# Two attention layers and an int8-weight feed-forward layer on one core

A Trainium2 kernel in raw Bass, and a series of changes to it. Each change is traced through the code, then its result is given.

The kernel normalizes the input and runs 16-head attention in `project_a`, `attend_a` and `gather_a`, a feed-forward layer with 8-bit weights in `ffn`, and attention over 128-token windows plus 32 picked keys in `pick_b` and `windows_b`. Each phase gives each engine that it uses its own instruction stream, and explicit semaphores order them. In `attend_a` the loop runs over head groups `i` and batches `par`: the sync queue loads stacked operands, the tensor engine makes scores and weighted sums, and the scalar engine exponentiates between them. In `windows_b` the tensor engine fills PSUM banks 4 and 5 in turn and the scalar engine empties them; `t_ready` counts the fills and `t_taken` the empties. Credits of `TC` = 7 placed on both counts at the start let the first projection use the same numbering as the steady loop.

## The inputs

The reference program's inputs, by name, type and shape:

~~~text
L0_attn_a_x: float32 [2, 1024, 128]
L0_attn_a_W: float32 [384, 128]
L0_attn_a_b: float32 [384]
L0_attn_b_norm_w: float32 [128]
L0_attn_b_w_q: float32 [128, 1024]
L0_attn_b_w_k: float32 [128, 1024]
L0_attn_b_w_v: float32 [128, 1024]
L0_attn_b_w_out: float32 [1024, 128]
L0_attn_b_scorer_w: float32 [128, 1]
L0_attn_b_scorer_b: float32 [1]
L0_ffn_weight_q: int8 [128, 128]
L0_ffn_weight_scale: float32 [128]
L0_ffn_bias: float32 [128]
~~~

## The kernel

This version passes the check below. Parts that the changes do not touch are left out, as marked.

~~~python
from contextlib import ExitStack
import concourse.bass as bass
from concourse import mybir
F32 = mybir.dt.float32
BF16 = mybir.dt.bfloat16
I8 = mybir.dt.int8
U32 = mybir.dt.uint32
ALU = mybir.AluOpType
ACT = mybir.ActivationFunctionType
X = mybir.AxisListType.X
P = 128
BATCH, SEQ, DIM = 2, 1024, 128
TILES = SEQ // P
NT = BATCH * TILES
BANK = 512
HEADS_A, HD_A = 16, 8
QUAD = 4
GROUPS = HEADS_A // QUAD
PARTS = 3
ROWS = PARTS * PARTS * HD_A
MROWS = ROWS + PARTS
BIG = -1.0e30
MAGIC = 1.5 * 2.0 ** 23
HEADS_B, HD_B = 16, 64
PAIRS = HEADS_B // 2
PICKED = 32
KEYS = P + PICKED
MAX_UNITS = []
# ... lines 29 to 31 left out
MAX_SLOTS = len(MAX_UNITS) + 1
PROB_GROUPS = []
# ... lines 34 to 38 left out
PROB_UNITS = []
for _g, (_c, _j, _lo, _w, _n) in enumerate(PROB_GROUPS):
    PROB_UNITS += [(_g, h, _n) for h in range(0, QUAD, _n)]
NG, NU = len(PROB_GROUPS), len(PROB_UNITS)
DIAG = [_j * P >= BANK * _c for _c, _j, *_ in PROB_GROUPS]
UNITS_OF = [[u for u, x in enumerate(PROB_UNITS) if x[0] == g] for g in range(NG)]
MASKED = [u for u, x in enumerate(PROB_UNITS) if DIAG[x[0]]]
PROB_SLOTS = NU // 2
SCORE_BANKS = 3
# ... lines 48 to 52 left out
def make_identity(pool, tile, made):
    pool.memset(tile[:], 0.0).then_inc(made, 1)
    pool.wait_ge(made, 1)
    pool.affine_select(out=tile[:], in_=tile[:], compare_op=ALU.not_equal, fill=1.0, base=0,
                       pattern=[[-1, P]], channel_multiplier=1).then_inc(made, 1)
def over(ap, shape):
    return ap.to_broadcast(shape)
class Chain:
# ... lines 61 to 66 left out
def build(nc, x, w, b, norm_w, w_q, w_k, w_v, w_out, scorer_w, scorer_b, ffn_w, ffn_s, ffn_b, out):
    xv = x.rearrange("b (t p) c -> p b t c", p=P)
    q_dram = nc.dram_tensor("q_dram", [PARTS, P, BATCH, SEQ], BF16, kind="Internal").ap()
    k_dram = nc.dram_tensor("k_dram", [PARTS, PARTS, P, BATCH, SEQ], BF16, kind="Internal").ap()
    v_dram = nc.dram_tensor("v_dram", [BATCH, GROUPS, P, TILES * QUAD * 32], F32, kind="Internal").ap()
    o_dram = nc.dram_tensor("o_dram", [BATCH, GROUPS, P, SEQ], F32, kind="Internal").ap()
    with ExitStack() as whole:
        def keep(name, shape, dt):
            return whole.enter_context(nc.sbuf_tensor(name, shape, dt))
        PS = whole.enter_context(nc.psum_tensor("PS", [P, 8, BANK], F32))
# ... lines 77 to 86 left out
def project_a(nc, PS, xs, ident, identb, causal, xv, w, b, q_dram, k_dram, v_dram):
    with ExitStack() as ctx:
        def sb(name, shape, dt):
            return ctx.enter_context(nc.sbuf_tensor(name, shape, dt))
        def sem(name):
            return ctx.enter_context(nc.semaphore(name))
# ... lines 93 to 119 left out
        def _(sp):
            for i in range(BATCH):
                sp.dma_start(xs[:, i], xv[:, i]).then_inc(x_in[i], 16)
            sp.dma_start(wsb[:], w.rearrange("(r p) c -> p r c", p=P)).then_inc(w_in, 16)
            for r in range(2):
                sp.dma_start(bcol[:, r:r + 1], b[P * r:P * (r + 1)].rearrange("(h d) -> d h", d=HD_A)[:, :, None],
                             allow_slow_non_contiguous=True).then_inc(w_in, 16)
            sp.dma_start(bvrow[:], over(b[2 * P:3 * P][None], [P, P])).then_inc(w_in, 16)
            for i in range(BATCH):
                sp.wait_ge(hi_made[0], 2 * (i + 1))
                sp.wait_ge(lo_made[0], i + 1)
                sp.dma_start(q_dram[:, :, i].rearrange("c p t -> p c t"), parts[:, 0, :, i]).then_inc(parts_out, 16)
                sp.wait_ge(hi_made[1], 2 * (i + 1))
                sp.wait_ge(lo_made[1], i + 1)
                for a in range(PARTS):
                    sp.dma_start(k_dram[a, :, :, i].rearrange("c p t -> p c t"),
                                 over(parts[:, 1, a, i][:, None], [P, PARTS, SEQ])).then_inc(parts_out, 16)
                sp.wait_ge(v_taken, TILES * (i + 1))
                sp.dma_start(v_dram[i].rearrange("g p n -> p g n"),
                             va[:, i].rearrange("p g j h d -> p g (j h d)")).then_inc(v_out, 16)
            sp.wait_ge(parts_out, 16 * 8)
            sp.wait_ge(v_out, 32)
        @block.gpsimd
        def _(pool):
            make_identity(pool, ident, id_made)
            make_identity(pool, identb, idb_made)
            pool.memset(causal[:], 0.0).then_inc(causal_made, 1)
            pool.wait_ge(causal_made, 1)
            pool.affine_select(out=causal[:], in_=causal[:], compare_op=ALU.is_ge, fill=BIG, base=0,
                               pattern=[[-1, P]], channel_multiplier=1).then_inc(causal_made, 1)
            pool.memset(va[:], 0.0).then_inc(va_made, 1)
            pool.wait_ge(va_made, 1)
            pool.memset(va[:, :, :, :, :, HD_A:HD_A + 1], 1.0).then_inc(va_made, 1)
            for i in range(BATCH):
                pool.wait_ge(hi_made[1], 2 * i + 1)
                pool.tensor_tensor(rest[:, 1, i], qk[:, 1, i], parts[:, 1, 0, i], ALU.subtract).then_inc(rest_made[1], 1)
                pool.wait_ge(rest_made[1], i + 1)
                pool.wait_ge(hi_made[1], 2 * i + 2)
                pool.tensor_tensor(parts[:, 1, 2, i], rest[:, 1, i], parts[:, 1, 1, i], ALU.subtract).then_inc(lo_made[1], 1)
# ... lines 159 to 185 left out
        def _(act):
            act.wait_ge(wT_ready, 1)
            for r in range(2):
                act.activation(wT[:, r].rearrange("p (d h) -> p d h", d=HD_A),
                               PS[:, 0, P * r:P * (r + 1)].rearrange("p (h d) -> p d h", d=HD_A), ACT.Copy).then_inc(wT_copied, 1)
            act.activation(wT[:, 2], PS[:, 0, 2 * P:3 * P], ACT.Copy).then_inc(wT_copied, 1)
            act.wait_ge(w_in, 64)
            for i in range(BATCH):
                layer_norm_act(act, xc[:, i], sq[:, i], st[:, 2, i], i, centred, squared, varied, rooted)
            for i in range(BATCH):
                for k in range(2):
                    act.wait_ge(hT_ready, 2 * i + k + 1)
                    act.activation(hT[:, i, BANK * k:BANK * (k + 1)], PS[:, 1 + 2 * i + k, :], ACT.Copy).then_inc(hT_copied, 1)
            for i in range(BATCH):
                for k in range(2):
# ... lines 201 to 203 left out
                for side, taken in ((1, k_taken), (0, q_taken)):
                    act.wait_ge(taken, 2 * (i + 1))
                    act.activation(parts[:, side, 0, i], qk[:, side, i], ACT.Copy).then_inc(hi_made[side], 1)
                for side in (1, 0):
                    act.wait_ge(rest_made[side], i + 1)
                    act.activation(parts[:, side, 1, i], rest[:, side, i], ACT.Copy).then_inc(hi_made[side], 1)
        @block.tensor
        def _(pe):
            pe.wait_ge(w_in, 64)
            pe.wait_ge(id_made, 2)
            for r in range(3):
# ... lines 215 to 223 left out
            for i in range(BATCH):
                for k in range(2):
# ... lines 226 to 235 left out
                    mm.then_inc(v_ready, 1)
def layer_norm(dve, chain, src, xc, sq, dst, st, i, centred, squared, varied, rooted, normed):
    chain(dve.tensor_reduce(st[0], src, X, ALU.add))
    chain(dve.tensor_scalar(st[1], st[0], 1.0 / DIM, None, ALU.mult))
    dve.tensor_tensor(xc, src, over(st[1][:, :, None], [P, TILES, DIM]), ALU.subtract).then_inc(centred, 1)
    dve.wait_ge(squared, i + 1)
    chain(dve.tensor_reduce(st[3], sq, X, ALU.add))
    dve.tensor_scalar(st[2], st[3], 1.0 / DIM, 1e-5, ALU.mult, ALU.add).then_inc(varied, 1)
    dve.wait_ge(rooted, i + 1)
    chain(dve.reciprocal(st[0], st[2]))
    dve.tensor_tensor(dst, xc, over(st[0][:, :, None], [P, TILES, DIM]), ALU.mult).then_inc(normed, 1)
def layer_norm_act(act, xc, sq, var, i, centred, squared, varied, rooted):
    act.wait_ge(centred, i + 1)
# ... lines 249 to 251 left out
def attend_a(nc, PS, ident, identb, causal, q_dram, k_dram, v_dram, o_dram):
    with ExitStack() as ctx:
        def sb(name, shape, dt):
            return ctx.enter_context(nc.sbuf_tensor(name, shape, dt))
        def sem(name):
            return ctx.enter_context(nc.semaphore(name))
# ... lines 258 to 279 left out
        CREDIT = SCORE_BANKS
        MCREDIT = 2
        LOADS = (PARTS + 1) * 16
# ... lines 283 to 293 left out
        def _(sp):
            load_stacks(sp, 0, 0, q1, k1, max_loaded[0])
            sp.wait_ge(ones_made, 1)
            load_stacks(sp, 0, 0, q2, k2, prob_loaded[0])
            load_v(sp, 0, 0)
            load_stacks(sp, 0, 1, q1, k1, max_loaded[1])
            def step(i, par, more_max, more_prob):
                q = i * 2 + par
                sp.wait_ge(parts_ready, q + 1)
                if par == 0:
                    sp.wait_ge(summed, i * (2 * NG))
                for h in range(QUAD):
                    n = PARTS * TILES
                    sp.dma_start(q2[ROWS:MROWS, par, h], nT[n * h:n * (h + 1), par]).then_inc(rows_loaded[par], 16)
                if more_max:
                    sp.wait_ge(max_scored, q * MAX_SLOTS + MAX_SLOTS)
                    sp.sem_inc(sp_met, 1)
                    load_stacks(sp, i + 1, par, q1, k1, max_loaded[par])
                if more_prob:
                    sp.wait_ge(summed, q * NG)
                    sp.sem_inc(sp_met, 1)
                    load_stacks(sp, i + par, 1 - par, q2, k2, prob_loaded[1 - par])
                    load_v(sp, i + par, 1 - par)
                for c in range(2):
                    sp.wait_ge(o_copied, q * 2 + c + 1)
                    sp.sem_inc(sp_met, 1)
                    sp.dma_start(o_dram[par, bass.ds(i, 1), :, BANK * c:BANK * (c + 1)].rearrange("g p n -> p (g n)"),
                                 ob[:, c]).then_inc(o_out[c], 16)
# ... lines 322 to 329 left out
        def _(pool):
            pool.memset(k2[64:96], 1.0).then_inc(ones_made, 1)
            zero = pool.to_reg(0.0)
            def step(i, par):
                for n, u in enumerate(MASKED):
                    g, h0, nh = PROB_UNITS[u]
                    w = PROB_GROUPS[g][3]
                    s = (NU * par + u) % PROB_SLOTS
                    pool.wait_ge(exped, i * (2 * NU) + NU * par + u + 1 + CREDIT)
                    pool.sem_inc(pool_met, 1)
                    v = probs[:, s, 0:nh * w].rearrange("p (h w) -> p h w", h=nh)[:, :, 0:P]
                    pool.affine_select(out=v, in_=v, compare_op=ALU.is_ge, fill=zero, base=0,
                                       pattern=[[0, nh], [1, P]], channel_multiplier=-1).then_inc(masked, 1)
            with pool.Fori(0, GROUPS - 1) as i:
                step(i, 0)
                step(i, 1)
            step(GROUPS - 1, 0)
            step(GROUPS - 1, 1)
        @block.vector
        def _(dve):
            dve.sem_inc(max_drained, MCREDIT)
            def maxima(i, par):
                q = i * 2 + par
                for k, (t, h0, nh) in enumerate(MAX_UNITS):
# ... lines 354 to 361 left out
                    dve.wait_ge(max_scored, q * MAX_SLOTS + k + 1)
                    dve.tensor_reduce(neg[:, par, h0:h0 + nh, t], src, X, ALU.max, negate=True).then_inc(max_drained, 1)
                dve.wait_ge(max_drained, q * MAX_SLOTS + MAX_SLOTS - 1 + MCREDIT)
                np_ = nparts[:, par]
# ... lines 366 to 368 left out
                dve.wait_ge(neg_chain, q * 4 + 2)
                dve.tensor_copy(np_[:, :, 1], nrest[:, par]).then_inc(neg_chain, 1)
                dve.wait_ge(neg_chain, q * 4 + 3)
                dve.tensor_tensor(np_[:, :, 2], nrest[:, par], np_[:, :, 1], ALU.subtract).then_inc(neg_chain, 1)
                s = (MAX_SLOTS * par + MAX_SLOTS - 1) % 2
                dve.wait_ge(max_scored, q * MAX_SLOTS + MAX_SLOTS)
                if par == 0:
                    dve.wait_ge(rows_loaded[0], i * 64)
                else:
                    dve.wait_ge(rows_loaded[1], i * 64)
                dve.tensor_copy(nT[:, par], PS[0:96, 2 * s, 0:P // 2].bitcast(BF16)).then_inc(parts_ready, 1)
                dve.wait_ge(parts_ready, q + 1)
                dve.sem_inc(max_drained, 1)
            maxima(0, 0)
            with dve.Fori(0, GROUPS - 1) as i:
                maxima(i, 1)
# ... lines 385 to 387 left out
        def _(act):
            act.sem_inc(exped, CREDIT)
            def step(i, par):
                q = i * 2 + par
                for u, (g, h0, nh) in enumerate(PROB_UNITS):
                    w = PROB_GROUPS[g][3]
                    at = NU * par + u
                    if at >= PROB_SLOTS:
                        act.wait_ge(summed, i * (2 * NG) + NG * ((at - PROB_SLOTS) // NU) + PROB_UNITS[(at - PROB_SLOTS) % NU][0] + 1)
                    else:
                        act.wait_ge(summed, i * (2 * NG))
                    act.wait_ge(scored, i * (2 * NU) + at + 1)
                    act.activation(probs[:, at % PROB_SLOTS, 0:nh * w], PS[:, 4 + at % SCORE_BANKS, 0:nh * w],
                                   ACT.Exp).then_inc(exped, 1)
                    if u == UNITS_OF[4][3]:
                        copy_out(i, par, 0)
                copy_out(i, par, 1)
            def copy_out(i, par, c):
                q = i * 2 + par
                act.wait_ge(o_out[c], q * 16)
                act.wait_ge(summed, q * NG + (4 if c == 0 else NG))
                act.activation(ob[:, c], PS[:, 7, :], ACT.Copy).then_inc(o_copied, 1)
            with act.Fori(0, GROUPS - 1) as i:
                step(i, 0)
# ... lines 412 to 415 left out
        def _(pe):
# ... lines 417 to 443 left out
            def score(i, par, u):
# ... lines 445 to 447 left out
                if u == 0:
                    pe.wait_ge(prob_loaded[par], (i + 1) * (LOADS + 16))
                    pe.wait_ge(rows_loaded[par], (i + 1) * 64)
                pe.wait_ge(exped, i * (2 * NU) + last_in_bank(at) + 1 + CREDIT)
                for n in range(nh):
                    mm = pe.matmul(PS[:, 4 + at % SCORE_BANKS, n * w:(n + 1) * w], k2[0:MROWS, par, h0 + n, P * j:P * (j + 1)],
                                   q2[0:MROWS, par, h0 + n, lo:lo + w], start=True, stop=True)
                mm.then_inc(scored, 1)
            def weigh(i, par, g):
# ... lines 457 to 461 left out
                else:
                    pe.wait_ge(exped, q * NU + last + 1 + CREDIT)
                if j == 0:
                    pe.wait_ge(o_copied, q * 2 + c)
                for h in range(QUAD):
                    u = UNITS_OF[g][h // per]
                    s = (NU * par + u) % PROB_SLOTS
                    mm = pe.matmul(PS[32 * h:32 * (h + 1), 7, lo - BANK * c:BANK], vb[:, par, j, h],
                                   probs[:, s, (h % per) * w:(h % per + 1) * w], start=j == 0, stop=j == 4 * c + 3)
                mm.then_inc(summed, 1)
            def step(i, par, ahead):
                i1, par1 = (i, 1) if par == 0 else (i + 1, 0)
                todo = list(range(MAX_SLOTS)) if ahead else []
                share = len(todo) / (NG + 1)
                taken = 0
                for g in range(NG + 1):
                    while todo and taken < share * (g + 1):
                        maximum(i1, par1, todo.pop(0))
                        taken += 1
                    if g < NG:
                        for u in UNITS_OF[g]:
                            score(i, par, u)
                    if g:
                        weigh(i, par, g - 1)
# ... lines 486 to 492 left out
def gather_a(nc, PS, xs, ident, o_dram):
    with ExitStack() as ctx:
        def sb(name, shape, dt):
            return ctx.enter_context(nc.sbuf_tensor(name, shape, dt))
        def sem(name):
            return ctx.enter_context(nc.semaphore(name))
# ... lines 499 to 505 left out
        def _(sp):
            for i in range(BATCH):
                sp.dma_start(oT[:, i], o_dram[i].rearrange("g p n -> p g n")).then_inc(o_in[i], 16)
        @block.tensor
        def _(pe):
            for i in range(BATCH):
                pe.wait_ge(o_in[i], 16)
                for t in range(TILES):
                    n = i * TILES + t
                    if n >= 8:
                        pe.wait_ge(scaled, n - 7)
                    for g in range(GROUPS):
                        mm = pe.transpose(PS[:, n % 8, P * g:P * (g + 1)], oT[:, i, g, P * t:P * (t + 1)], ident[:])
                    mm.then_inc(turned, 1)
        @block.vector
        def _(dve):
            for n in range(NT):
                bank = PS[:, n % 8, :].rearrange("p (h d) -> p h d", d=32)
                dve.wait_ge(turned, n + 1)
                dve.reciprocal(inv[:, n], bank[:, :, HD_A]).then_inc(inverted, 1)
                dve.wait_ge(inverted, n + 1)
                dve.tensor_tensor(y[:, n // TILES, n % TILES].rearrange("p (h d) -> p h d", d=HD_A), bank[:, :, 0:HD_A],
                                  over(inv[:, n, :, None], [P, HEADS_A, HD_A]), ALU.mult).then_inc(scaled, 1)
        @block.gpsimd
        def _(pool):
            for n in range(NT):
                pool.wait_ge(scaled, n + 1)
                i, t = n // TILES, n % TILES
                pool.tensor_tensor(xs[:, i, t], xs[:, i, t], y[:, i, t], ALU.add).then_inc(added, 1)
def ffn(nc, PS, xs, identb, wq, ws, wb, out):
    with ExitStack() as ctx:
        def sb(name, shape, dt):
            return ctx.enter_context(nc.sbuf_tensor(name + ("_2" if out is not None else "_1"), shape, dt))
        def sem(name):
            return ctx.enter_context(nc.semaphore(name + ("_2" if out is not None else "_1")))
        shape = [P, BATCH, TILES, DIM]
        w8 = sb("w8", [P, P], I8)
        wbf = sb("wbf", [P, P], BF16)
        wqT = sb("wqT", [P, P], BF16)
        wsrow = sb("wsrow", [P, P], F32)
        brow = sb("brow", [P, P], F32)
        xc, sq, xn = sb("fxc", shape, F32), sb("fsq", shape, F32), sb("fxn", shape, F32)
        st = sb("fst", [P, 4, BATCH, TILES], F32)
# ... lines 549 to 556 left out
        divided, clipped, rounded = sem("divided"), sem("clipped"), sem("rounded")
        turned, copied, multiplied, rescaled = sem("fturned"), sem("fcopied"), sem("multiplied"), sem("rescaled")
        biased, weighted, added, stored = sem("biased"), sem("weighted"), sem("fadded"), sem("fstored")
        block = ctx.enter_context(nc.Block())
        @block.sync
        def _(sp):
            sp.dma_start(w8[:], wq).then_inc(w_in, 16)
            sp.dma_start(wsrow[:], over(ws[None], [P, P])).then_inc(w_in, 16)
            sp.dma_start(brow[:], over(wb[None], [P, P])).then_inc(w_in, 16)
            if out is not None:
                for i in range(BATCH):
                    sp.wait_ge(added, i + 1)
                    sp.dma_start(out[:, i], xs[:, i]).then_inc(stored, 16)
                sp.wait_ge(stored, 16 * BATCH)
        @block.vector
        def _(dve):
            chain = Chain(dve, dve_chain)
            for i in range(BATCH):
                layer_norm(dve, chain, xs[:, i], xc[:, i], sq[:, i], xn[:, i], [st[:, k, i] for k in range(4)],
                           i, centred, squared, varied, rooted, normed)
                dve.wait_ge(normed, i + 1)
                chain(dve.tensor_reduce(amax[:, 0, i], xn[:, i], X, ALU.max, apply_absolute_value=True))
                chain(dve.tensor_scalar(amax[:, 2, i], amax[:, 0, i], 1e-6, 1.0 / 127.0, ALU.max, ALU.mult))
                chain(dve.reciprocal(amax[:, 3, i], amax[:, 2, i]))
                dve.tensor_tensor(xc[:, i], xn[:, i], over(amax[:, 3, i, :, None], [P, TILES, DIM]), ALU.mult).then_inc(divided, 1)
                dve.wait_ge(clipped, i + 1)
                dve.tensor_scalar(xq[:, i], xc[:, i], MAGIC, MAGIC, ALU.add, ALU.subtract).then_inc(rounded, 1)
            for i in range(BATCH):
                dve.wait_ge(w_in, 48)
                dve.wait_ge(rescaled, TILES * (i + 1))
                dve.tensor_tensor(xn[:, i], acc[:, i], over(wsrow[:, None], [P, TILES, P]), ALU.mult).then_inc(weighted, 1)
                dve.wait_ge(weighted, i + 1)
                dve.wait_ge(biased, i + 1)
                dve.tensor_tensor(xs[:, i], xs[:, i], xn[:, i], ALU.add).then_inc(added, 1)
        @block.gpsimd
        def _(pool):
            for i in range(BATCH):
                pool.wait_ge(divided, i + 1)
                pool.tensor_scalar(xc[:, i], xc[:, i], 127.0, -128.0, ALU.min, ALU.max).then_inc(clipped, 1)
            for i in range(BATCH):
                pool.wait_ge(w_in, 48)
                pool.tensor_tensor(xs[:, i], xs[:, i], over(brow[:, None], [P, TILES, P]), ALU.add).then_inc(biased, 1)
        @block.scalar
        def _(act):
            act.wait_ge(w_in, 48)
            act.activation(wbf[:], w8[:], ACT.Copy).then_inc(w_cast, 1)
            for i in range(BATCH):
                layer_norm_act(act, xc[:, i], sq[:, i], st[:, 2, i], i, centred, squared, varied, rooted)
                if i == 0:
                    act.wait_ge(w_turned, 1)
                    act.activation(wqT[:], PS[:, 6, 0:P // 2].bitcast(BF16), ACT.Copy).then_inc(w_copied, 1)
            for i in range(BATCH):
                act.wait_ge(turned, i + 1)
                act.activation(xqT[:, i], PS[:, i].bitcast(BF16), ACT.Copy).then_inc(copied, 1)
                for t in range(TILES):
                    if t % 4 == 0:
                        act.wait_ge(multiplied, 2 * i + t // 4 + 1)
                    act.activation(acc[:, i, t], PS[:, 2 + 2 * i + t // 4, P * (t % 4):P * (t % 4 + 1)], ACT.Copy,
                                   scale=amax[:, 2, i, t:t + 1]).then_inc(rescaled, 1)
        @block.tensor
        def _(pe):
            pe.wait_ge(w_cast, 1)
            pe.transpose(PS[:, 6, 0:P // 2].bitcast(BF16), wbf[:], identb[:]).then_inc(w_turned, 1)
            for i in range(BATCH):
                pe.wait_ge(rounded, i + 1)
                for t in range(TILES):
                    mm = pe.transpose(PS[:, i, P // 2 * t:P // 2 * (t + 1)].bitcast(BF16), xq[:, i, t], identb[:])
                mm.then_inc(turned, 1)
            pe.wait_ge(w_copied, 1)
            for i in range(BATCH):
                pe.wait_ge(copied, i + 1)
                for t in range(TILES):
                    mm = pe.matmul(PS[:, 2 + 2 * i + t // 4, P * (t % 4):P * (t % 4 + 1)], xqT[:, i, P * t:P * (t + 1)], wqT[:],
                                   start=True, stop=True)
                    if t % 4 == 3:
                        mm.then_inc(multiplied, 1)
def attend_b(nc, PS, xs, ident, identb, causal, norm_w, w_q, w_k, w_v, w_out, scorer_w, scorer_b):
    with ExitStack() as ctx:
        def sb(name, shape, dt):
            return ctx.enter_context(nc.sbuf_tensor(name, shape, dt))
# ... lines 637 to 646 left out
def pick_b(nc, PS, xs, ident, causal, norm_w, w_q, w_k, w_v, w_out, scorer_w, scorer_b, wq, wk, wv, wo, hT, masks, kT, vg):
    with ExitStack() as ctx:
        def sb(name, shape, dt):
            return ctx.enter_context(nc.sbuf_tensor(name, shape, dt))
        def sem(name):
            return ctx.enter_context(nc.semaphore(name))
# ... lines 653 to 682 left out
        def _(sp):
            sp.dma_start(nw[:], norm_w[:, None], allow_slow_non_contiguous=True).then_inc(s_in, 16)
            sp.dma_start(scb[:], over(scorer_b[None], [BATCH, 1]), allow_slow_non_contiguous=True).then_inc(s_in, 16)
            sp.wait_ge(scw_zeroed, 1)
            for i in range(BATCH):
                sp.dma_start(scw[:, i, i:i + 1], scorer_w, allow_slow_non_contiguous=True).then_inc(s_in, 16)
            for dst, src in ((wk, w_k), (wv, w_v), (wq, w_q)):
                sp.dma_start(dst[:], src).then_inc(w_in, 16)
            sp.dma_start(wo[:], w_out.rearrange("(r p) n -> p r n", p=P)).then_inc(w_in, 16)
            sp.wait_ge(w_in, 64)
        @block.gpsimd
        def _(pool):
            pool.memset(scw[:], 0.0).then_inc(scw_zeroed, 1)
            pool.memset(vg[:], 0.0).then_inc(vg_zeroed, 1)
            pool.iota(token[:], [[P, TILES]], base=0, channel_multiplier=1, allow_small_or_imprecise_dtypes=True).then_inc(consts, 1)
            pool.memset(rows[:], 0.0).then_inc(consts, 1)
            pool.wait_ge(consts, 2)
            pool.affine_select(out=rows[:], in_=rows[:], compare_op=ALU.not_equal, fill=1.0, base=0,
                               pattern=[[-1, BATCH], [0, P]], channel_multiplier=1).then_inc(consts, 1)
            for i in range(BATCH):
                pool.tensor_copy(masks[:, i, :, 0:P], over(causal[:, None], [P, TILES, P])).then_inc(causal_copied, 1)
            for i in range(BATCH):
                pool.wait_ge(normed, i + 1)
                pool.tensor_tensor(xs[:, i], xs[:, i], xn[:, i], ALU.add).then_inc(summed, 1)
        @block.vector
        def _(dve):
# ... lines 709 to 743 left out
            for r in range(4):
                dve.memset(vg[32 * r:32 * (r + 1), :, :, r, HD_B:HD_B + 1], 1.0).then_inc(vg_copied, 1)
            for i in range(BATCH):
                dve.wait_ge(vg_ready, i + 1)
                for r in range(4):
                    src = PS[32 * r:32 * (r + 1), 2 + 2 * i:4 + 2 * i, :].rearrange("p b n -> p (b n)").rearrange(
                        "p (g r d) -> p g r d", g=HEADS_B // 4, r=4)[:, :, r]
                    dve.tensor_copy(vg[32 * r:32 * (r + 1), i, :, r, 0:HD_B], src).then_inc(vg_copied, 1)
        @block.scalar
        def _(act):
            for i in range(BATCH):
                layer_norm_act(act, xc[:, i], sq[:, i], st[:, 2, i], i, centred, squared, varied, rooted)
                act.wait_ge(normed, i + 1)
                act.activation(sq[:, i], xn[:, i], ACT.Square).then_inc(squared2, 1)
                act.wait_ge(varied2, i + 1)
                act.activation(st2[:, 2, i], st2[:, 2, i], ACT.Sqrt).then_inc(rooted2, 1)
            act.wait_ge(s_in, 64)
            for i in range(BATCH):
                for k in range(2):
                    act.wait_ge(turned, 2 * i + k + 1)
                    act.activation(hT[:, i, BANK * k:BANK * (k + 1)], PS[:, 2 * i + k, :], ACT.Copy, scale=nw[:, 0:1]).then_inc(copied, 1)
            for i in range(BATCH):
                act.wait_ge(gathered, i + 1)
                act.activation(hg[:, i], over(PS[:, 7, PICKED * i:PICKED * (i + 1)][:, None], [P, 4, PICKED]), ACT.Copy,
                               scale=nw[:, 0:1]).then_inc(hg_copied, 1)
        @block.tensor
        def _(pe):
# ... lines 771 to 793 left out
            pe.wait_ge(hg_copied, BATCH)
            pe.wait_ge(w_in, 64)
            for r in range(PAIRS):
                mm = pe.matmul(PS[:, 0, BATCH * PICKED * r:BATCH * PICKED * (r + 1)], wk[:, P * r:P * (r + 1)], hg[:, :, 0], start=True, stop=True)
# ... lines 798 to 805 left out
def windows_b(nc, PS, xs, ident, identb, wq, wk, wv, wo, hT, masks, kT, vg):
    with ExitStack() as ctx:
        def sb(name, shape, dt):
            return ctx.enter_context(nc.sbuf_tensor(name, shape, dt))
        def sem(name):
            return ctx.enter_context(nc.semaphore(name))
# ... lines 812 to 831 left out
        UNITS = [(0, 6), (6, 6), (12, 4)]
        T = {"q0": 0, "q1": 1, "k0": 2, "k1": 3, "v0": 4, "v1": 5, "pg": 6, "p0": 7, "p1": 8, "p2": 9, "p3": 10, "o0": 11, "o1": 12}
        NTI = len(T)
        NO = 5
        OC = 1
        TC = NTI - 6
        def t_index(i, par, name, first=False):
            n = (i * 2 + par) * NTI + T[name] + (TC if first else 0)
            if T[name] < 6:
                return n
            return n + (NTI - 6 if isinstance(i, int) and (i, par) == (TILES - 1, 1) else NTI)
        def t_bank(par, name, first=False):
            return 4 + t_index(0, par, name, first) % 2
        @block.sync
        def _(sp):
            def load(i, par):
                sp.dma_start(hw[:, par], hT[:, par, bass.ds(i * P, P)]).then_inc(h_in[par], 16)
                sp.dma_start(mw[:, par], masks[:, par, bass.ds(i, 1)].rearrange("p o k -> p (o k)")).then_inc(m_in[par], 16)
            load(0, 0)
            load(0, 1)
            def step(i):
                for par in range(2):
                    sp.wait_ge(t_ready, (i * 2 + par + 1) * NTI)
                    sp.wait_ge(s_ready, (i * 2 + par) * 3 + 3)
                    sp.sem_inc(sp_met, 1)
                    load(i + 1, par)
            with sp.Fori(0, TILES - 1) as i:
                step(i)
        @block.gpsimd
        def _(pool):
            pool.memset(vw[:, :, :, HD_B:HD_B + 1], 1.0).then_inc(v_ones, 1)
        @block.vector
        def _(dve):
            dve.sem_inc(o_taken, OC)
            def softmax(i, par, u):
                n = (i * 2 + par) * 3 + u
                h0, nh = UNITS[u]
                s = 2 * ((3 * par + u) % 2)
                per = nh // 2
                full = PS[:, s:s + 2, 0:KEYS * per].rearrange("p b (h k) -> p b h k", h=per)
                mx = nmax[:, par, h0:h0 + nh].rearrange("p (h b) -> p b h", b=2)
                dve.wait_ge(s_ready, n + 1)
                dve.tensor_reduce(mx, full, X, ALU.max).then_inc(s_maxed, 1)
                if u == 0:
                    dve.wait_ge(t_ready, (i * 2 + par) * NTI)
                dve.wait_ge(s_maxed, n + 1)
                for b in range(2):
                    ins = dve.tensor_tensor(pr[:, par, h0 + b:h0 + nh:2], full[:, b], over(mx[:, b][:, :, None], [P, per, KEYS]),
                                            ALU.subtract)
                ins.then_inc(s_taken, 1)
            def values(i, par, g):
                n = i * 2 + par
                bank = PS[:, 6 + (NO * par + g) % 2, 0:4 * (HD_B + 1)].rearrange("p (h d) -> p h d", h=4)
                dve.wait_ge(o_ready, n * NO + g + 1)
                dve.reciprocal(inv[:, par, 4 * g:4 * g + 4], bank[:, :, HD_B]).then_inc(o_inv, 1)
                if g == 0:
                    dve.wait_ge(t_ready, n * NTI + NTI)
                dve.wait_ge(o_inv, n * 4 + g + 1)
                dve.tensor_tensor(o[:, 4 * g:4 * g + 4], bank[:, :, 0:HD_B], over(inv[:, par, 4 * g:4 * g + 4, None], [P, 4, HD_B]),
                                  ALU.mult).then_inc(o_taken, 1)
# ... lines 892 to 896 left out
            def step(i, par, ahead):
                i1, par1 = (i, 1) if par == 0 else (i + 1, 0)
                for g in range(4):
                    values(i, par, g)
                if ahead:
                    softmax(i1, par1, 0)
                    softmax(i1, par1, 1)
                output(i, par)
                if ahead:
                    softmax(i1, par1, 2)
# ... lines 907 to 909 left out
                step(i, 0, True)
                step(i, 1, True)
            step(TILES - 1, 0, True)
            step(TILES - 1, 1, False)
        @block.scalar
        def _(act):
            act.sem_inc(t_taken, TC)
            def take(i, par, name, first=False):
                n = i * 2 + par
                bank = PS[:, t_bank(par, name, first), :]
                four = bank.rearrange("p (r t) -> p r t", r=4)
                act.wait_ge(t_ready, t_index(i, par, name, first) + 1)
                k = int(name[-1]) if name != "pg" else 0
                if name[0] == "q":
                    if k == 0:
                        act.wait_ge(s_ready, n * 3)
                    ins = act.activation(qT[:, par, 4 * k:4 * k + 4], four, ACT.Copy, scale=float(HD_B) ** -0.5)
                elif name[0] == "k":
# ... lines 928 to 935 left out
                else:
                    ins = act.activation(oT[:, 4 * k:4 * k + 4], four, ACT.Copy)
                ins.then_inc(t_taken, 1)
            def exponential(i, par, u):
                n = (i * 2 + par) * 3 + u
                h0, nh = UNITS[u]
                act.wait_ge(s_taken, n + 1)
                v = pr[:, par, h0:h0 + nh, 0:P]
                act.activation(v, v, ACT.Exp).then_inc(exped, 1)
                if u == 2:
                    act.activation(prg[:, par], pr[:, par, :, P:KEYS], ACT.Exp).then_inc(exped, 1)
            def step(i, par, ahead):
                i1, par1 = (i, 1) if par == 0 else (i + 1, 0)
                if ahead:
                    for name in ("q0", "q1", "k0", "k1", "v0", "v1"):
                        take(i1, par1, name)
                for name in ("pg", "p0", "p1", "p2", "p3"):
                    take(i, par, name)
                if ahead:
                    exponential(i1, par1, 0)
                    exponential(i1, par1, 1)
                take(i, par, "o0")
                take(i, par, "o1")
                if ahead:
                    exponential(i1, par1, 2)
            for name in ("q0", "q1", "k0", "k1", "v0", "v1"):
                take(0, 0, name, first=True)
            for u in range(3):
                exponential(0, 0, u)
            with act.Fori(0, TILES - 1) as i:
                step(i, 0, True)
                step(i, 1, True)
            step(TILES - 1, 0, True)
            step(TILES - 1, 1, False)
        @block.tensor
        def _(pe):
            pe.sem_inc(t_ready, TC)
            def item(i, par, name, first=False):
                pe.wait_ge(t_taken, t_index(i, par, name, first) - 1)
                return PS[:, t_bank(par, name, first), :]
            def project(i, par, first=False):
                pe.wait_ge(h_in[par], (i + 1) * 16)
                for name, w in (("q", wq), ("k", wk)):
                    for k in range(2):
                        bank = item(i, par, f"{name}{k}", first)
                        for r in range(4):
                            c = P * (4 * k + r)
                            mm = pe.matmul(bank[:, P * r:P * (r + 1)], w[:, c:c + P], hw[:, par], start=True, stop=True)
                        mm.then_inc(t_ready, 1)
                for k in range(2):
                    bank = item(i, par, f"v{k}", first)
                    pe.matmul(bank, hw[:, par], wv[:, BANK * k:BANK * (k + 1)], start=True, stop=True).then_inc(t_ready, 1)
            def scores(i, par, u, first=False, free=False):
                n = (i * 2 + par) * 3 + u
                h0, nh = UNITS[u]
                s = 2 * ((3 * par + u) % 2)
                if u == 0:
                    pe.wait_ge(t_taken, t_index(i, par, "k1", first) + 1)
                    pe.wait_ge(m_in[par], (i + 1) * 16)
                if not free:
                    pe.wait_ge(s_taken, n - 1)
                per = nh // 2
                for k in range(per):
                    for b in range(2):
                        lo = HD_B * b
                        pe.matmul(PS[:, s + b, KEYS * k:KEYS * (k + 1)], qT[lo:lo + HD_B, par, h0 // 2 + k],
                                  kT[lo:lo + HD_B, par, h0 // 2 + k], start=k == 0, stop=False, skip_group_check=True)
                for b in range(2):
                    mm = pe.matmul(PS[:, s + b, 0:KEYS * per], identb[:], over(mw[:, par][:, None], [P, per, KEYS]),
                                   start=False, stop=True, skip_group_check=True)
                mm.then_inc(s_ready, 1)
            def turn_probs(i, par, name):
                bank = item(i, par, name)
                if name == "pg":
                    pe.wait_ge(exped, (i * 2 + par) * 4 + 4)
                for r in range(4):
                    if name == "pg":
# ... lines 1013 to 1015 left out
                    mm = pe.transpose(bank[:, P * r:P * (r + 1)], src, ident[:])
                mm.then_inc(t_ready, 1)
            def weigh(i, par, g):
                n = i * 2 + par
                bank = PS[:, 6 + (NO * par + g) % 2, 0:4 * (HD_B + 1)]
                pe.wait_ge(o_taken, n * NO + g - 1 + OC)
                pe.wait_ge(t_taken, t_index(i, par, f"p{g}") + 1)
                pe.matmul(bank, pgT[:, g], vg[:, par, g].rearrange("p h d -> p (h d)"), start=True, stop=False, skip_group_check=True)
                for r in range(4):
# ... lines 1025 to 1028 left out
            def turn_values(i, par, k):
# ... lines 1030 to 1032 left out
                for r in range(4):
                    e = 2 * (4 * k + r)
                    mm = pe.transpose(bank[:, P * r:P * (r + 1)], o[:, e:e + 2].rearrange("p h d -> p (h d)"), ident[:])
                mm.then_inc(t_ready, 1)
            def output(i, par):
                n = i * 2 + par
                pe.wait_ge(t_taken, t_index(i, par, "o1") + 1)
                bank = PS[:, 6 + (NO * par + 4) % 2, 0:DIM]
                pe.wait_ge(o_taken, n * NO + 4 - 1 + OC)
# ... lines 1042 to 1044 left out
            def step(i, par, ahead):
                i1, par1 = (i, 1) if par == 0 else (i + 1, 0)
                if ahead:
                    project(i1, par1)
                turn_probs(i, par, "pg")
                turn_probs(i, par, "p0")
                turn_probs(i, par, "p1")
                weigh(i, par, 0)
                turn_probs(i, par, "p2")
                weigh(i, par, 1)
                turn_probs(i, par, "p3")
                weigh(i, par, 2)
                weigh(i, par, 3)
                if ahead:
                    scores(i1, par1, 0)
                    scores(i1, par1, 1)
                turn_values(i, par, 0)
                turn_values(i, par, 1)
                output(i, par)
                if ahead:
                    scores(i1, par1, 2)
            pe.wait_ge(v_ones, 1)
            project(0, 0, first=True)
            for u in range(3):
                scores(0, 0, u, first=True, free=u < 2)
            with pe.Fori(0, TILES - 1) as i:
                step(i, 0, True)
                step(i, 1, True)
            step(TILES - 1, 0, True)
            step(TILES - 1, 1, False)
_INS = ["L0_attn_a_x", "L0_attn_a_W", "L0_attn_a_b", "L0_attn_b_norm_w", "L0_attn_b_w_q", "L0_attn_b_w_k", "L0_attn_b_w_v",
        "L0_attn_b_w_out", "L0_attn_b_scorer_w", "L0_attn_b_scorer_b", "L0_ffn_weight_q", "L0_ffn_weight_scale",
        "L0_ffn_bias"]
def kernel(**inputs):
    import numpy as _np
    import concourse.bacc as _bacc
    from concourse import mybir as _mybir
    from concourse.bass_utils import run_bass_kernel_spmd as _run
    nc = _bacc.Bacc("TRN2", target_bir_lowering=False, num_devices=1)
    arrays, args = {}, []
    for name in _INS:
        a = _np.ascontiguousarray(inputs[name])
        arrays[f"in_{name}_dram"] = a
        args.append(nc.dram_tensor(f"in_{name}_dram", a.shape, _mybir.dt.from_np(a.dtype), kind="ExternalInput").ap())
    args.append(nc.dram_tensor("out_dram", (BATCH, SEQ, DIM), F32, kind="ExternalOutput").ap())
    build(nc, *args)
    return _run(nc, [arrays], core_ids=[0]).results[0]["out_dram"]
~~~

## The check

Each version is built for the chip and then run in the instruction-level simulator with its race detector on. The run must end, and the outputs must be finite and agree with the reference within bounds. A version can fail by a data race (a PSUM bank conflict among them), a semaphore race, a deadlock, NaN or inf, wrong values, a read of memory that it has not written, or a refusal by the build. The simulator fills memory that was never written with NaN and refuses most reads of bytes that still belong to an earlier tile.

## Change 1, to the kernel above

~~~diff
--- before.py
+++ after.py
@@ -3,7 +3,7 @@
 from concourse import mybir
 F32 = mybir.dt.float32
 BF16 = mybir.dt.bfloat16
-I8 = mybir.dt.int8
+I32 = mybir.dt.int32
 U32 = mybir.dt.uint32
 ALU = mybir.AluOpType
 ACT = mybir.ActivationFunctionType
@@ -300,8 +300,6 @@
             def step(i, par, more_max, more_prob):
                 q = i * 2 + par
                 sp.wait_ge(parts_ready, q + 1)
-                if par == 0:
-                    sp.wait_ge(summed, i * (2 * NG))
                 for h in range(QUAD):
                     n = PARTS * TILES
                     sp.dma_start(q2[ROWS:MROWS, par, h], nT[n * h:n * (h + 1), par]).then_inc(rows_loaded[par], 16)
@@ -372,10 +370,7 @@
                 dve.tensor_tensor(np_[:, :, 2], nrest[:, par], np_[:, :, 1], ALU.subtract).then_inc(neg_chain, 1)
                 s = (MAX_SLOTS * par + MAX_SLOTS - 1) % 2
                 dve.wait_ge(max_scored, q * MAX_SLOTS + MAX_SLOTS)
-                if par == 0:
-                    dve.wait_ge(rows_loaded[0], i * 64)
-                else:
-                    dve.wait_ge(rows_loaded[1], i * 64)
+                dve.wait_ge(rows_loaded[par], i * 64)
                 dve.tensor_copy(nT[:, par], PS[0:96, 2 * s, 0:P // 2].bitcast(BF16)).then_inc(parts_ready, 1)
                 dve.wait_ge(parts_ready, q + 1)
                 dve.sem_inc(max_drained, 1)
@@ -539,7 +534,7 @@
         def sem(name):
             return ctx.enter_context(nc.semaphore(name + ("_2" if out is not None else "_1")))
         shape = [P, BATCH, TILES, DIM]
-        w8 = sb("w8", [P, P], I8)
+        w64 = sb("w64", [P, P, 2], I32)
         wbf = sb("wbf", [P, P], BF16)
         wqT = sb("wqT", [P, P], BF16)
         wsrow = sb("wsrow", [P, P], F32)
@@ -560,7 +555,7 @@
         block = ctx.enter_context(nc.Block())
         @block.sync
         def _(sp):
-            sp.dma_start(w8[:], wq).then_inc(w_in, 16)
+            sp.dma_start(w64[:].rearrange("p c w -> p (c w)"), wq.bitcast(I32)).then_inc(w_in, 16)
             sp.dma_start(wsrow[:], over(ws[None], [P, P])).then_inc(w_in, 16)
             sp.dma_start(brow[:], over(wb[None], [P, P])).then_inc(w_in, 16)
             if out is not None:
@@ -599,7 +594,7 @@
         @block.scalar
         def _(act):
             act.wait_ge(w_in, 48)
-            act.activation(wbf[:], w8[:], ACT.Copy).then_inc(w_cast, 1)
+            act.activation(wbf[:], w64[:, :, 0], ACT.Copy).then_inc(w_cast, 1)
             for i in range(BATCH):
                 layer_norm_act(act, xc[:, i], sq[:, i], st[:, 2, i], i, centred, squared, varied, rooted)
                 if i == 0:
@@ -1084,6 +1079,8 @@
     arrays, args = {}, []
     for name in _INS:
         a = _np.ascontiguousarray(inputs[name])
+        if a.dtype.kind in "iu":
+            a = a.astype(_np.int64)
         arrays[f"in_{name}_dram"] = a
         args.append(nc.dram_tensor(f"in_{name}_dram", a.shape, _mybir.dt.from_np(a.dtype), kind="ExternalInput").ap())
     args.append(nc.dram_tensor("out_dram", (BATCH, SEQ, DIM), F32, kind="ExternalOutput").ap())
~~~

The change loads the FFN weights as 64-bit integers viewed as I32 pairs, casts integer inputs on the host, drops the sync queue's `summed` wait in `attend_a`, and merges two `rows_loaded` waits. Two things are to be checked: whether every `score` read of `q2[ROWS:MROWS, 0]` finishes before the next rows land there, and whether `w64[:, :, 0]` holds each weight's full value.

For i ≥ 1 the last reader of `q2[ROWS:MROWS, 0]` is `score(i - 1, 0, u)`. The sync queue's preceding step has q = 2i − 1 and ends with `sp.wait_ge(o_copied, q * 2 + c + 1)`, which is 4i at c = 1. `copy_out` adds two per q, so 4i needs `copy_out(i - 1, 1, 1)`, which waits for `summed` ≥ q·NG + NG = 2i·NG, exactly the removed threshold. `weigh` raises `summed` behind those scores, and the Trainium skill (TensorE: Matmul & The Clock Gate) says matmuls complete in program order. The reads are over before the rows are issued; at i = 0 there are none. `rows_loaded[par]` names the same two semaphores.

The sync queue copied `wq` into the I8 tile `w8`, and a DMA from that queue cannot cast, so the weights lie in −128..127. As int64, 128 × 8 = 1024 bytes per partition fill the 128 × 2 I32 words of `w64`, low word first, with equal dtypes on both sides. The high word is only sign extension, so `w64[:, :, 0]` is the full value, exact in BF16.

Verdict: it passes the check.

Result: the version passed the check.

## Change 2, on top of change 1

~~~diff
--- before.py
+++ after.py
@@ -300,6 +300,8 @@
             def step(i, par, more_max, more_prob):
                 q = i * 2 + par
                 sp.wait_ge(parts_ready, q + 1)
+                if par == 0:
+                    sp.wait_ge(summed, i * (2 * NG))
                 for h in range(QUAD):
                     n = PARTS * TILES
                     sp.dma_start(q2[ROWS:MROWS, par, h], nT[n * h:n * (h + 1), par]).then_inc(rows_loaded[par], 16)
@@ -370,7 +372,10 @@
                 dve.tensor_tensor(np_[:, :, 2], nrest[:, par], np_[:, :, 1], ALU.subtract).then_inc(neg_chain, 1)
                 s = (MAX_SLOTS * par + MAX_SLOTS - 1) % 2
                 dve.wait_ge(max_scored, q * MAX_SLOTS + MAX_SLOTS)
-                dve.wait_ge(rows_loaded[par], i * 64)
+                if par == 0:
+                    dve.wait_ge(rows_loaded[0], i * 64)
+                else:
+                    dve.wait_ge(rows_loaded[1], i * 64)
                 dve.tensor_copy(nT[:, par], PS[0:96, 2 * s, 0:P // 2].bitcast(BF16)).then_inc(parts_ready, 1)
                 dve.wait_ge(parts_ready, q + 1)
                 dve.sem_inc(max_drained, 1)
@@ -847,6 +852,7 @@
             def step(i):
                 for par in range(2):
                     sp.wait_ge(t_ready, (i * 2 + par + 1) * NTI)
+                    sp.sem_inc(sp_met, 1)
                     sp.wait_ge(s_ready, (i * 2 + par) * 3 + 3)
                     sp.sem_inc(sp_met, 1)
                     load(i + 1, par)
~~~

The change puts back the sync queue's `summed` wait for `par == 0` in `attend_a`, splits the `rows_loaded` wait into two branches, and adds an `sp_met` increment in `windows_b`. Two things are to be checked: whether `summed` can reach `i * (2 * NG)` without needing the rows held behind that wait, and whether any wait on `sp_met` agrees with two increments per `load`.

The rows behind the restored wait feed `score(i, 0, u)`, which needs `rows_loaded[0]` ≥ (i + 1) * 64. `summed` rises by NG per (i, par), so i * (2 * NG) needs the weighs through (i − 1, 1). In the tensor engine's `step`, each `score` and `weigh` carries that step's own (i, par); only `maximum` runs ahead. Those weighs use rows issued by earlier sync steps. The sync queue has also just passed `o_copied` ≥ 4i at the end of `step(i - 1, 1)`, and `copy_out(i - 1, 1, 1)` itself waited for `summed` ≥ 2i·NG. The wait is already met on arrival and closes no circle. The two branches name the semaphores that `rows_loaded[par]` named in the version it starts from.

`sp_met` gains a second increment per `load`, 28 over 7 trips, which cannot delay a `wait_ge`. `load` keeps both waits before it: `t_ready` counts `project`, and `s_ready` counts `scores`, the readers of `hw` and `mw`. The new data is announced by `h_in[par]` and `m_in[par]`. No part of that handoff rests on `sp_met`.

Verdict: it passes the check.

Result: the version passed the check.

## Change 3, to the kernel above

~~~diff
--- before.py
+++ after.py
@@ -990,17 +990,17 @@
                 h0, nh = UNITS[u]
                 s = 2 * ((3 * par + u) % 2)
                 if u == 0:
-                    pe.wait_ge(t_taken, t_index(i, par, "k1", first) + 1)
+                    pe.wait_ge(t_taken, t_index(i, par, "k1") + 1)
                     pe.wait_ge(m_in[par], (i + 1) * 16)
-                if not free:
+                if not first:
                     pe.wait_ge(s_taken, n - 1)
                 per = nh // 2
-                for k in range(per):
-                    for b in range(2):
-                        lo = HD_B * b
-                        pe.matmul(PS[:, s + b, KEYS * k:KEYS * (k + 1)], qT[lo:lo + HD_B, par, h0 // 2 + k],
-                                  kT[lo:lo + HD_B, par, h0 // 2 + k], start=k == 0, stop=False, skip_group_check=True)
                 for b in range(2):
+                    for k in range(per):
+                        h = h0 + per * b + k
+                        rr, lo = h // 2, HD_B * (h % 2)
+                        pe.matmul(PS[:, s + b, KEYS * k:KEYS * (k + 1)], qT[lo:lo + HD_B, par, rr], kT[lo:lo + HD_B, par, rr],
+                                  start=k == 0, stop=False, skip_group_check=True)
                     mm = pe.matmul(PS[:, s + b, 0:KEYS * per], identb[:], over(mw[:, par][:, None], [P, per, KEYS]),
                                    start=False, stop=True, skip_group_check=True)
                 mm.then_inc(s_ready, 1)
@@ -1065,8 +1065,9 @@
                     scores(i1, par1, 2)
             pe.wait_ge(v_ones, 1)
             project(0, 0, first=True)
+            pe.sem_inc(t_ready, NTI - 6)
             for u in range(3):
-                scores(0, 0, u, first=True, free=u < 2)
+                scores(0, 0, u, first=u < 2)
             with pe.Fori(0, TILES - 1) as i:
                 step(i, 0, True)
                 step(i, 1, True)
~~~

The change makes `scores` place contiguous heads in each bank, alters its `t_taken` and `s_taken` waits, and adds a `t_ready` increment of `NTI - 6` after the first `project`. Two things are to be checked: whether the head order in `PS` matches the one `softmax` writes to `pr`, and whether `t_ready` counts agree with every `t_index` wait.

Unit 0 has h0 = 0 and `per` = 3, so `scores` now puts heads 0, 1, 2 in bank `s` through `h = h0 + per * b + k`. `softmax` still writes that bank to `pr[:, par, h0 + b:h0 + nh:2]`, which is heads 0, 2, 4. The probabilities land under wrong heads, a fault that only the final comparison of outputs meets.

`t_ready` starts at `TC` = 7 and the first `project` adds six, reaching 13; the new `pe.sem_inc(t_ready, NTI - 6)` adds 7 more. The `v1` item waits for `t_taken` ≥ 11, which orders the increments through `k1`, up to 11. The sequencer increment waits only for dispatch, as the Trainium skill (PSUM — Partial Sum Buffer) states, so 11 + 7 = 18 is possible with `v0` and `v1` in flight. The sync queue's `t_ready` ≥ 13 can thus be met either way: a semaphore race during the run. `s_ready` ≥ 3 still protects `hw` there, but `take(0, 1, "q0")` needs 14, finds 20, and on a chip can read bank 5 before its matmul.

Verdict: it fails with a semaphore race.

Result: the version failed with a semaphore race.

~~~text
SemaphoreRace: SP (I-5328) waits for semaphore $216 t_ready >= 13, which can be met by PE (I-4465) (incremented it to 7), PE (I-4472) (incremented it to 8), PE (I-4477) (incremented it to 9), PE (I-4482) (incremented it to 10), PE (I-4487) (incremented it to 11), PE (I-4489) (incremented it to 12), PE (I-4491) (incremented it to 13) and also by PE (I-4465) (incremented it to 7), PE (I-4472) (incremented it to 8), PE (I-4477) (incremented it to 9), PE (I-4482) (incremented it to 10), PE (I-4487) (incremented it to 11), PE (I-4492) (incremented it to 20): on hardware the wait may pass after either.
~~~

## Change 4, to the kernel above

~~~diff
--- before.py
+++ after.py
@@ -851,7 +851,7 @@
             load(0, 1)
             def step(i):
                 for par in range(2):
-                    sp.wait_ge(t_ready, (i * 2 + par + 1) * NTI)
+                    sp.wait_ge(t_ready, t_index(i, par, "v1") + 1)
                     sp.wait_ge(s_ready, (i * 2 + par) * 3 + 3)
                     sp.sem_inc(sp_met, 1)
                     load(i + 1, par)
@@ -867,16 +867,22 @@
                 n = (i * 2 + par) * 3 + u
                 h0, nh = UNITS[u]
                 s = 2 * ((3 * par + u) % 2)
+                if nh == 6:
+                    src = PS[:, s:s + 2, 0:3 * KEYS].rearrange("p b (h k) -> p b h k", h=3)
+                    parts = [(src[:, b], h0 + 3 * b, 3) for b in range(2)]
+                    full, cut = src, lambda a: a.rearrange("p (b h) k -> p b h k", b=2)
+                else:
+                    full = PS[:, s:s + 2, 0:2 * KEYS].rearrange("p b (h k) -> p b h k", h=2)
+                b = 2
                 per = nh // 2
-                full = PS[:, s:s + 2, 0:KEYS * per].rearrange("p b (h k) -> p b h k", h=per)
-                mx = nmax[:, par, h0:h0 + nh].rearrange("p (h b) -> p b h", b=2)
                 dve.wait_ge(s_ready, n + 1)
-                dve.tensor_reduce(mx, full, X, ALU.max).then_inc(s_maxed, 1)
+                dve.tensor_reduce(nmax[:, par, h0:h0 + nh].rearrange("p (b h) -> p b h", b=b), full, X, ALU.max).then_inc(s_maxed, 1)
                 if u == 0:
                     dve.wait_ge(t_ready, (i * 2 + par) * NTI)
                 dve.wait_ge(s_maxed, n + 1)
-                for b in range(2):
-                    ins = dve.tensor_tensor(pr[:, par, h0 + b:h0 + nh:2], full[:, b], over(mx[:, b][:, :, None], [P, per, KEYS]),
+                for k in range(b):
+                    hs = h0 + per * k
+                    ins = dve.tensor_tensor(pr[:, par, hs:hs + per], full[:, k], over(nmax[:, par, hs:hs + per, None], [P, per, KEYS]),
                                             ALU.subtract)
                 ins.then_inc(s_taken, 1)
             def values(i, par, g):
@@ -913,12 +919,11 @@
             step(TILES - 1, 1, False)
         @block.scalar
         def _(act):
-            act.sem_inc(t_taken, TC)
-            def take(i, par, name, first=False):
+            def take(i, par, name):
                 n = i * 2 + par
-                bank = PS[:, t_bank(par, name, first), :]
+                bank = PS[:, t_bank(par, name), :]
                 four = bank.rearrange("p (r t) -> p r t", r=4)
-                act.wait_ge(t_ready, t_index(i, par, name, first) + 1)
+                act.wait_ge(t_ready, t_index(i, par, name) + 1)
                 k = int(name[-1]) if name != "pg" else 0
                 if name[0] == "q":
                     if k == 0:
@@ -959,7 +964,8 @@
                 if ahead:
                     exponential(i1, par1, 2)
             for name in ("q0", "q1", "k0", "k1", "v0", "v1"):
-                take(0, 0, name, first=True)
+                take(0, 0, name)
+            act.sem_inc(t_taken, NTI - 6)
             for u in range(3):
                 exponential(0, 0, u)
             with act.Fori(0, TILES - 1) as i:
@@ -969,38 +975,38 @@
             step(TILES - 1, 1, False)
         @block.tensor
         def _(pe):
-            pe.sem_inc(t_ready, TC)
             def item(i, par, name, first=False):
-                pe.wait_ge(t_taken, t_index(i, par, name, first) - 1)
-                return PS[:, t_bank(par, name, first), :]
+                if not first:
+                    pe.wait_ge(t_taken, t_index(i, par, name) - 1)
+                return PS[:, t_bank(par, name), :]
             def project(i, par, first=False):
                 pe.wait_ge(h_in[par], (i + 1) * 16)
                 for name, w in (("q", wq), ("k", wk)):
                     for k in range(2):
-                        bank = item(i, par, f"{name}{k}", first)
+                        bank = item(i, par, f"{name}{k}", first and (name, k) in (("q", 0), ("q", 1)))
                         for r in range(4):
                             c = P * (4 * k + r)
                             mm = pe.matmul(bank[:, P * r:P * (r + 1)], w[:, c:c + P], hw[:, par], start=True, stop=True)
                         mm.then_inc(t_ready, 1)
                 for k in range(2):
-                    bank = item(i, par, f"v{k}", first)
+                    bank = item(i, par, f"v{k}")
                     pe.matmul(bank, hw[:, par], wv[:, BANK * k:BANK * (k + 1)], start=True, stop=True).then_inc(t_ready, 1)
-            def scores(i, par, u, first=False, free=False):
+            def scores(i, par, u, first=False):
                 n = (i * 2 + par) * 3 + u
                 h0, nh = UNITS[u]
                 s = 2 * ((3 * par + u) % 2)
                 if u == 0:
-                    pe.wait_ge(t_taken, t_index(i, par, "k1", first) + 1)
+                    pe.wait_ge(t_taken, t_index(i, par, "k1") + 1)
                     pe.wait_ge(m_in[par], (i + 1) * 16)
-                if not free:
+                if not first:
                     pe.wait_ge(s_taken, n - 1)
                 per = nh // 2
-                for k in range(per):
-                    for b in range(2):
-                        lo = HD_B * b
-                        pe.matmul(PS[:, s + b, KEYS * k:KEYS * (k + 1)], qT[lo:lo + HD_B, par, h0 // 2 + k],
-                                  kT[lo:lo + HD_B, par, h0 // 2 + k], start=k == 0, stop=False, skip_group_check=True)
                 for b in range(2):
+                    for k in range(per):
+                        h = h0 + per * b + k
+                        rr, lo = h // 2, HD_B * (h % 2)
+                        pe.matmul(PS[:, s + b, KEYS * k:KEYS * (k + 1)], qT[lo:lo + HD_B, par, rr], kT[lo:lo + HD_B, par, rr],
+                                  start=k == 0, stop=False, skip_group_check=True)
                     mm = pe.matmul(PS[:, s + b, 0:KEYS * per], identb[:], over(mw[:, par][:, None], [P, per, KEYS]),
                                    start=False, stop=True, skip_group_check=True)
                 mm.then_inc(s_ready, 1)
@@ -1065,8 +1071,9 @@
                     scores(i1, par1, 2)
             pe.wait_ge(v_ones, 1)
             project(0, 0, first=True)
+            pe.sem_inc(t_ready, NTI - 6)
             for u in range(3):
-                scores(0, 0, u, first=True, free=u < 2)
+                scores(0, 0, u, first=u < 2)
             with pe.Fori(0, TILES - 1) as i:
                 step(i, 0, True)
                 step(i, 1, True)
~~~

The change gives each score bank contiguous heads, drops the `first` offset in favour of `NTI - 6` increments after the first projection, and lowers the sync queue's `t_ready` threshold. Two things are to be checked: whether `load` overwrites `hw` only after `project` has read it, and whether each `t_ready` or `t_taken` wait around those increments implies completed access to its bank.

The first `project` raises `t_ready` from 0 to 6, and `pe.sem_inc(t_ready, NTI - 6)` then adds 7. Before its `load`, the sync queue waits for `t_index(0, 0, "v1") + 1` = 6. The `v1` item waits for `t_taken` ≥ 4, so the four q and k increments are ordered first. A sequencer increment waits for dispatch, not completion, so 4 + 7 = 11 can arrive with `v0` and `v1` in flight. The wait for 6 can be met by their completion or by the credit, which is a semaphore race. `hw` itself would be safe on a chip: `s_ready` ≥ 3 follows and matmuls complete in program order.

The bank waits have no such cover. `take(0, 0, "v0")` needs `t_ready` ≥ 5 and can pass on 11 while its matmul still writes bank 4. On the other count, `project(0, 1)` needs `t_taken` ≥ 12 for `q0`; five takes plus the credit of 7 give 12 with the take of `v1` still reading bank 5, the bank `q0` writes.

Verdict: it fails with a semaphore race.

Result: the version failed with a semaphore race.

~~~text
SemaphoreRace: SP (I-5327) waits for semaphore $216 t_ready >= 6, which can be met by PE (I-4472) (incremented it to 1), PE (I-4476) (incremented it to 2), PE (I-4481) (incremented it to 3), PE (I-4486) (incremented it to 4), PE (I-4488) (incremented it to 5), PE (I-4490) (incremented it to 6) and also by PE (I-4472) (incremented it to 1), PE (I-4476) (incremented it to 2), PE (I-4481) (incremented it to 3), PE (I-4486) (incremented it to 4), PE (I-4491) (incremented it to 13): on hardware the wait may pass after either.
~~~
